# A change to a kernel

A Trainium2 kernel in Tile. Each change is traced through the code before it is run; then its result is given, and at the end why.

## The inputs

From the reference program:

~~~python
kernel_name = 'mk_adaln_d2_jaxref_r4_88abc0'
~~~

The reference program's inputs, by name, type and shape:

~~~text
L0_attn_hidden_states: float32 [16, 512, 256]
L0_attn_Wq: float32 [256, 256]
L0_attn_Wk: float32 [256, 256]
L0_attn_Wv: float32 [256, 256]
L0_attn_Wlr: float32 [32, 256]
L0_attn_Wg: float32 [256, 256]
L0_attn_Wo: float32 [256, 256]
L0_attn_cq: float32 [256, 4]
L0_attn_ck: float32 [256, 4]
L0_attn_cv: float32 [256, 4]
L0_attn_W_in_init: float32 [1, 4, 16, 16]
L0_attn_W_out_init: float32 [1, 4, 16, 16]
L0_attn_ln_g: float32 [16]
L0_attn_ln_b: float32 [16]
L0_ffn_U1: float32 [256, 64]
L0_ffn_V1: float32 [64, 1024]
L0_ffn_b1: float32 [1024]
L0_ffn_U2: float32 [1024, 64]
L0_ffn_V2: float32 [64, 256]
L0_ffn_b2: float32 [256]
L0_c: float32 [16, 256]
L0_wmod: float32 [256, 1536]
L1_attn_w_attn: float32 [768, 256]
L1_attn_w_proj: float32 [256, 256]
L1_ffn_W_r: float32 [256, 256]
L1_ffn_W_k: float32 [256, 256]
L1_ffn_W_v: float32 [256, 256]
L1_ffn_mu_r: float32 [256]
L1_ffn_mu_k: float32 [256]
L1_c: float32 [16, 256]
L1_wmod: float32 [256, 1536]
~~~

## The kernel

This version passes the check below. Parts that the changes do not touch are left out, as marked.

~~~python
import math
from contextlib import ExitStack
import numpy as np
import concourse.bass as bass
import concourse.tile as tile
from concourse import mybir
from concourse._compat import with_exitstack
F32 = mybir.dt.float32
BF16 = mybir.dt.bfloat16
AF = mybir.ActivationFunctionType
ALU = mybir.AluOpType
AX = mybir.AxisListType
PSUM = bass.MemoryType.PSUM
P = 128
B, T, C = 16, 512, 256
H, D, R = 16, 16, 4
CH = 16
TB = 128
NC = TB // CH
HB = 8
G = 4
NH = B // HB
NU = NH * (T // TB)
PT = 32
NPC = TB // PT
CPP = PT // CH
WIN, NGLOB = 64, 4
NKEY = WIN + TB
NS = 4
# ... lines 30 to 38 stand in the diff
    both[:, :P] = np.eye(P, dtype=np.float32)
    both[:, P:] = first[None, :]
    return both
def attention_masks():
    q = np.tile(np.arange(WIN), 2)[:, None]
    j = np.arange(TB)[None, :]
    inner = (j > q) & (j <= q + WIN)
# ... lines 46 to 50 left out
def parity_scales():
# ... lines 52 to 54 left out
    group, slot = ch // 32, ch % 32
    sel = -(slot[:, None] == np.arange(NS)[None, :]).astype(np.float32)
    k2, pair, _ = np.unravel_index(np.arange(32), (2, 4, NGLOB))
# ... lines 58 to 69 left out
    return np.ascontiguousarray(np.concatenate([p.astype(np.float32) for p in parts], 1))
@with_exitstack
def adaln_blocks(ctx: ExitStack, tc: tile.TileContext, a: dict, out: bass.AP):
    nc = tc.nc
    mul, add, sub = ALU.mult, ALU.add, ALU.subtract
# ... lines 75 to 90 stand in the diff
    def weight(name, rows, cols):
        t = ctile([P, rows // P, cols], f"w_{name}")
        nc.sync.dma_start(t, a[name].rearrange("(k p) m -> p k m", p=P))
        return t
    def plain(name, shape):
        t = ctile(shape, f"c_{name}")
        nc.sync.dma_start(t, a[name])
        return t
    w_qkv = [weight(n, C, C) for n in ("WqT", "WkT", "WvT")]
    conv_w = []
    for n in ("cq", "ck", "cv"):
        t = ctile([P, 2, 4], f"w_{n}")
        nc.sync.dma_start(t, a[n].rearrange("(k p) j -> p k j", p=P))
        nc.vector.tensor_scalar(t[:, :, 3:4], t[:, :, 3:4], 1.0, None, add)
        conv_w.append(t)
    w_lr = weight("WlrT", C, 2 * H)
    w_g = weight("WgT", C, C)
# ... lines 108 to 118 stand in the diff
    w_v = weight("W_vT", C, C)
    mu = plain("mu", [P, 2, 2])
    mu1 = ctile([P, 2, 2], "mu1")
    nc.vector.tensor_scalar(mu1, mu, -1.0, 1.0, mul, add)
    marks = plain("parity", [P, 8 + NS + 2 * 32 + C])
# ... lines 124 to 133 left out
    for b in range(HB):
        nc.sync.dma_start(w_init[b * H : (b + 1) * H], a["W_init"].rearrange("n (h x) -> h n x", h=H))
    mhalf = ctile([P, 1], "mhalf")
    nc.vector.memset(mhalf, -0.5)
    def rsqrt(x, n):
        nc.gpsimd.tensor_tensor(x, x, mhalf.to_broadcast([P, n]), ALU.pow)
    def log_sigmoid_tail(src, tmp):
# ... lines 141 to 146 stand in the diff
        nc.scalar.activation(tmp, tmp, AF.Exp)
    gates = dram.tile([4, B, C], F32, tag="gates", name="gates")
    mods = []
    with tc.tile_pool(name="mod", bufs=1) as mp:
# ... lines 151 to 157 left out
        for layer in range(2):
# ... lines 159 to 167 left out
            for n, part in enumerate((0, 1, 3, 4)):
                for half in range(2):
                    dst = pm[:, (2 * n + half) * B : (2 * n + half + 1) * B]
                    col = part * C + half * P
                    for k in range(2):
                        nc.tensor.matmul(
                            dst, lhsT=wm[:, k, col : col + P], rhs=cT[:, k, :], start=k == 0, stop=k == 1
# ... lines 175 to 179 left out
            pg = bank(f"pg{layer}")
# ... lines 181 to 188 left out
                    )
            mag = mp.tile([B, 2 * C], F32, tag="mag", name=f"mag{layer}")
            nc.scalar.activation(mag, pg[:B, :], AF.Abs)
            nc.vector.tensor_scalar(mag, mag, 0.25, None, ALU.max)
# ... lines 193 to 198 stand in the diff
            )
    tails = ctile([P, 6, B, 3], "tails")
    kglob = ctile([P, 2, B, 32], "kglob")
    nc.gpsimd.memset(kglob, 0.0)
    maxima = [ctile([P, P], f"maxima{n}") for n in range(2)]
# ... lines 204 to 211 stand in the diff
        return spilled[name]
# ... lines 213 to 220 stand in the diff
        mv = work.tile([P, G, 2], F32, tag="mv", name=f"mv_{tag}")
        for b in range(G):
            st = work.tile([P, 6], F32, tag="st", name=f"st_{tag}_{b}", bufs=4)
            nc.vector.bn_stats(st, x[:, b, :])
            nc.vector.bn_aggr(mv[:, b, :], st)
        rs = work.tile([P, G], F32, tag="rs", name=f"rs_{tag}")
        nc.gpsimd.tensor_scalar(rs, mv[:, :, 1], EPS, None, add)
        rsqrt(rs, G)
        for b2 in range(G // 2):
            pt = bank(f"pt_{tag}_{b2}")
            for n in range(2):
                b = 2 * b2 + n
                xn = work.tile([P, C], F32, tag="xn", name=f"xn_{tag}_{b}", bufs=2)
                nc.vector.tensor_scalar(xn, x[:, b, :], mv[:, b, 0:1], rs[:, b : b + 1], sub, mul)
                for k in range(2):
                    nc.tensor.transpose(pt[:, (2 * n + k) * P : (2 * n + k + 1) * P], xn[:, k * P : (k + 1) * P], ident)
            for n in range(2):
                b = 2 * b2 + n
                for k in range(2):
                    nc.scalar.activation(
                        hT[:, k, b, :],
                        pt[:, (2 * n + k) * P : (2 * n + k + 1) * P],
                        AF.Identity,
# ... lines 244 to 256 stand in the diff
    def place(u):
        return u % NH, u // NH
    def load_x(u, g, name):
        half, tb = place(u)
        b0 = half * HB + g * G
# ... lines 262 to 338 stand in the diff
        t = fw[:, 4 * half * XW : 4 * (half + 1) * XW]
        part = lambda n, m: t[:, n * XW : (n + m) * XW].rearrange("p (r d) -> p r d", d=D)
        return dict(w_in=part(0, 1), w_in1=part(1, 1), w_out=part(2, 1), w_outs=part(2, 2))
    fws = [fast(half) for half in range(NH)]
    for f in fws:
        for n, name in enumerate(("w_in", "w_out")):
            nc.vector.tensor_copy(f[name], w_init[:, n, :].rearrange("p (r d) -> p r d", d=D))
# ... lines 346 to 352 stand in the diff
        engine.tensor_tensor(pr, tok.unsqueeze(1).to_broadcast(every), w.unsqueeze(2).to_broadcast(every), mul)
        nc.vector.tensor_reduce(dst, pr, AX.X, add)
    def outer(half, engine, hid, tok, tag):
        pr = big(half, f"pd_{tag}").rearrange("p (r d t) -> p r d t", r=R, d=D)
        every = [P, R, D, CH]
        engine.tensor_tensor(pr, hid.unsqueeze(2).to_broadcast(every), tok.unsqueeze(1).to_broadcast(every), mul)
        return pr
    def exp_tokens(half, s, n, tag):
        mx = small(half, f"mx_{tag}", n)
# ... lines 362 to 364 left out
        nc.scalar.activation(e, e, AF.Exp, scale=1.0 / math.sqrt(D))
# ... lines 366 to 374 left out
        nc.scalar.activation(x, x, AF.Exp, scale=-0.5)
    def over_d(t):
        return t.unsqueeze(1).to_broadcast([P, D, PT])
    def sum_d(t, x, tag):
        nc.vector.tensor_reduce(t, x.rearrange("p d t -> p t d"), AX.X, add)
    def load_piece(u, pc):
        half = place(u)[0]
# ... lines 382 to 390 stand in the diff
        log_sigmoid_tail(lr, tmp)
        nc.vector.scalar_tensor_tensor(lr, lr, 0.0, tmp, ALU.max, add)
        s["lr"] = lr
        for n in "kq":
            sq = big(half, f"sq_{n}{tag}")[:, : D * PT].rearrange("p (d t) -> p d t", d=D)
            nc.scalar.activation(sq, s[n], AF.Square)
            ss = small(half, f"ss_{n}{tag}", PT)
            sum_d(ss, sq, tag)
            inverse_root(ss)
            nc.gpsimd.tensor_tensor(s[n], s[n], over_d(ss), mul)
        return s
    def recur(u, pc, c, s):
        half = place(u)[0]
        f = fws[half]
        tag = f"{u}_{pc}_{c}"
# ... lines 406 to 412 stand in the diff
        w_in, w_in1, w_out, w_outs = f["w_in"], f["w_in1"], f["w_out"], f["w_outs"]
        sc = small(half, f"scs{tag}", 2 * XW).rearrange("p (r t) -> p r t", r=R)
        scores(half, nc.vector, k, w_in, sc[:, :, :CH], f"k{tag}")
        scores(half, nc.vector, q, w_in, sc[:, :, CH:], f"q{tag}")
        p_out = exp_tokens(half, sc[:, :, :CH], R, f"k{tag}")
        mx = small(half, f"mr{tag}", 2 * CH)
# ... lines 419 to 460 left out
        po = upto
# ... lines 462 to 464 left out
    def finish_piece(u, pc, s):
        half = place(u)[0]
# ... lines 467 to 476 left out
        nc.vector.tensor_scalar(var, var, 1.0 / D, EPS, mul, add)
        inverse_root(var)
        nc.gpsimd.tensor_tensor(o, o, over_d(var), mul)
        nc.sync.dma_start(spilled[f"o{tag}"].rearrange("b h d t -> (b h) d t"), o)
    def finish_fast_weights(u, g, x):
# ... lines 482 to 490 stand in the diff
                    oT[:, k2, :, pc * PT : (pc + 1) * PT],
                    spilled[f"o{u}_{pc}"][gs, k2 * H // 2 : (k2 + 1) * H // 2].rearrange("b h d t -> (h d) b t"),
# ... lines 493 to 501 stand in the diff
                    nc.tensor.matmul(
                        po[:, n * C : (n + 1) * C],
                        lhsT=oT[:, k, 2 * b2 + n, :],
                        rhs=w_o[:, k, :],
# ... lines 506 to 558 stand in the diff
        if inner:
            mixed = stage.tile([P, G, C], F32, tag="mixed", name=f"mixed{i}_{g}", bufs=1)
            vglob = stage.tile([P, G, C], F32, tag="vglob", name=f"vglob{i}_{g}", bufs=1)[:32]
            nc.sync.dma_start(keys[:, :, :, :WIN], spilled[f"keys{i - NH}_{g}"])
            nc.sync.dma_start(mixed[:WIN], spilled[f"values{i - NH}_{g}"])
            nc.sync.dma_start(vglob, spilled[f"vglob{half}_{g}"])
        qs = stage.tile([P, 2, G, 2, 2, WIN], F32, tag="qs", name=f"qs{i}_{g}", bufs=1)
        for k2 in range(2):
            pp = bank(f"pq{i}_{g}_{k2}")
            for k in range(2):
                nc.tensor.matmul(
                    pp, lhsT=w_attn[:, k, k2 * P : (k2 + 1) * P], rhs=hf[k], start=k == 0, stop=k == 1
                )
            for par in range(2):
                nc.scalar.activation(
# ... lines 574 to 576 left out
                    scale=parity[:, par : par + 1],
                )
            pp = bank(f"pk{i}_{g}_{k2}")
            for k in range(2):
                nc.tensor.matmul(
                    pp, lhsT=w_attn[:, k, C + k2 * P : C + (k2 + 1) * P], rhs=hf[k], start=k == 0, stop=k == 1
                )
            nc.scalar.copy(keys[:, k2, :, WIN:], pp.rearrange("p (b t) -> p b t", b=G))
            if tb == 0:
                every = [P, G, 4, NGLOB]
                nc.gpsimd.tensor_tensor(
                    kglob[:, k2, gs, k2 * 16 : (k2 + 1) * 16].rearrange("p b (j g) -> p b j g", j=4),
                    keys[:, k2, :, WIN : WIN + NGLOB].unsqueeze(2).to_broadcast(every),
# ... lines 590 to 595 stand in the diff
                for k in range(2):
                    nc.tensor.matmul(
                        pv[:, n * C : (n + 1) * C],
                        lhsT=hT[:, k, 2 * b2 + n, :],
                        rhs=w_attn[:, k, 2 * C :],
# ... lines 601 to 603 left out
            nc.scalar.copy(values[:, 2 * b2 : 2 * b2 + 2, :].rearrange("p b c -> p (b c)"), pv)
        if inner:
            nc.sync.dma_start(mixed[WIN:], values[:WIN])
        if not last:
            nc.sync.dma_start(spill(f"keys{i}_{g}", [P, 2, G, WIN]), keys[:, :, :, TB:])
# ... lines 609 to 620 stand in the diff
        def add_mask(dst, query_first):
            m = masks[:, 0 if query_first else 3]
            if inner:
                m = m.unsqueeze(1).to_broadcast([P, NS, P])
            else:
                m = masks[:, 1:3] if query_first else masks[:, 4:6]
                m = m.unsqueeze(1).to_broadcast([P, 2, 2, P])
            nc.tensor.matmul(dst, lhsT=ident_bf, rhs=m, start=False, stop=True, skip_group_check=True)
        def mm(dst, lhsT, rhs, start=False):
# ... lines 630 to 643 stand in the diff
                        mm(sc[j][:, s * P : (s + 1) * P], q(k2, blk)[rows], window(b, k2, blk)[rows], s == 0)
                mx = maxima[b % 2]
                for j in range(4):
                    add_mask(sc[j], True)
                    nc.vector.tensor_reduce(
                        mx[:, 32 * j : 32 * j + NS], sc[j].rearrange("p (s k) -> p s k", s=NS), AX.X, ALU.max
                    )
                if inner:
                    sg = bank(f"sg{tag}")
                    for s, k2, blk in slots:
                        mm(sg[:, 16 * s : 16 * (s + 1)], q(k2, blk), kglob[:, k2, bb, 16 * k2 : 16 * (k2 + 1)], s == 0)
                    mg = work.tile([P, 16], F32, tag="mg", name=f"mg{tag}", bufs=2)
                    nc.vector.tensor_reduce(
                        mg, sg[:, :64].rearrange("p (x g) -> p x g", g=NGLOB), AX.X, ALU.max
# ... lines 658 to 668 stand in the diff
                        mm(st[j][:, s * P : (s + 1) * P], window(b, k2, blk)[rows], q(k2, blk)[rows], s == 0)
                for s, k2, blk in slots:
# ... lines 671 to 689 stand in the diff
                            for j in range(4):
                                cols = slice(k2 * P + 32 * j, k2 * P + 32 * (j + 1))
                                mm(dst[32 * j : 32 * (j + 1), k2 * 2 * P : (k2 + 1) * 2 * P], v[:, cols], pg, k2 == 0)
                for s, k2, blk in slots:
                    v = mixed if inner and blk == 0 else values
                    for j in range(4):
                        cols = slice(k2 * P + 32 * j, k2 * P + 32 * (j + 1))
# ... lines 697 to 702 left out
                for s, k2, blk in slots:
                    for j in range(4):
                        mm(
                            pz[32 * j : 32 * (j + 1), s * P : (s + 1) * P],
                            ones,
# ... lines 708 to 722 stand in the diff
                            po[:, n * C : (n + 1) * C],
                            lhsT=yT[:, k2, par].rearrange("p n t -> p (n t)"),
                            rhs=w_proj[:, k2, par, :],
# ... lines 726 to 738 stand in the diff
            else:
                nc.gpsimd.tensor_copy(hp[:, k, :, 0:1], hlast[:, k, gs, :])
        if tb < T // TB - 1:
            for k in range(2):
# ... lines 743 to 755 stand in the diff
                nc.tensor.matmul(
                    pk,
                    lhsT=w_k[:, k, k2 * P : (k2 + 1) * P],
                    rhs=xk[:, k].rearrange("p b t -> p (b t)"),
                    start=k == 0,
                    stop=k == 1,
                )
# ... lines 763 to 783 stand in the diff
                    nc.tensor.matmul(
                        pv[:, n * C : (n + 1) * C],
                        lhsT=ka[:, k, 2 * b2 + n, :],
                        rhs=w_v[:, k, :],
                        start=k == 0,
                        stop=k == 1,
                    )
# ... lines 791 to 841 stand in the diff
    I = {k: np.asarray(v) for k, v in inputs.items()}
    cont = np.ascontiguousarray
    arrays = {
        "x": cont(I["L0_attn_hidden_states"]),
# ... lines 846 to 853 left out
        "WoT": cont(I["L0_attn_Wo"].T),
        "cq": cont(I["L0_attn_cq"]),
        "ck": cont(I["L0_attn_ck"]),
        "cv": cont(I["L0_attn_cv"]),
        "W_init": cont(
            np.stack([I[f"L0_attn_W_{n}_init"][0].transpose(1, 0, 2).reshape(-1) for n in ("in", "out")])
# ... lines 860 to 870 stand in the diff
        "w_projT": cont(I["L1_attn_w_proj"].T),
        "W_rT": cont(I["L1_ffn_W_r"].T),
        "W_kT": cont(I["L1_ffn_W_k"].T),
        "W_vT": cont(I["L1_ffn_W_v"].T),
        "mu": cont(np.stack([I["L1_ffn_mu_r"], I["L1_ffn_mu_k"]]).reshape(2, 2, P).transpose(2, 0, 1)),
        "c1T": cont(I["L1_c"].T),
# ... lines 877 to 888 left out
~~~

## The check

Each version is built for the chip and then run in the instruction-level simulator with its race detector on. The run must end, and the outputs must be finite and agree with the reference within bounds. A version can fail by a data race, a semaphore race, a deadlock, NaN or inf, wrong values, a read of memory that it has not written, or a refusal by the build. The simulator fills memory that was never written with NaN and refuses most reads of bytes that still belong to an earlier tile. Tile gives a tile its slot at its first write; tiles of one tag take their slots in the order in which the code first writes them, while other ready work may be reordered; a deadlock over slots is found when the kernel is built.

## Change 1, to the kernel above

~~~diff
--- before.py
+++ after.py
@@ -30,9 +30,7 @@
 F, RANK = 1024, 64
 EPS = 1e-5
 FAR = -(2.0**100)
-GELU_C = 0.044715
-GELU_K = math.sqrt(2.0 / math.pi)
-SIG_FLOOR = 40.0
+STEPS = dict(recur=7, prepare=12, mlp=9, later=31)
 def fast_weights_constants():
     first = (np.arange(R * D * CH) % CH != 0).astype(np.float32)
     both = np.zeros((P, P + R * D * CH), np.float32)
@@ -75,16 +73,20 @@
     const = ctx.enter_context(tc.tile_pool(name="const", bufs=1))
     dram = ctx.enter_context(tc.tile_pool(name="dram", bufs=1, space=bass.MemoryType.DRAM))
     ps_w = ctx.enter_context(tc.tile_pool(name="ps_w", bufs=1, space=PSUM))
-    ps = ctx.enter_context(tc.tile_pool(name="ps", bufs=7, space=PSUM))
+    ps = ctx.enter_context(tc.tile_pool(name="ps", bufs=3, space=PSUM))
+    ps_a = ctx.enter_context(tc.tile_pool(name="ps_a", bufs=4, space=PSUM))
     nc.scalar.preload_act_table_set("natural_log_exp_and_others")
     def ctile(shape, name):
         return const.tile(shape, F32, tag=name, name=name)
     def bank(name):
         return ps.tile([P, 512], F32, tag="bank", name=name)
-    def t2k(name, shape=None):
-        return work.tile(shape or [P, 512], F32, tag="t2k", name=name, bufs=6)
-    def t4k(name, shape=None):
-        return work.tile(shape or [P, 1024], F32, tag="t4k", name=name, bufs=3)
+    def abank(name):
+        return ps_a.tile([P, 512], F32, tag="abank", name=name)
+    RING = dict(a=3, b=4, c=7)
+    def t2k(stream, name, shape=None):
+        return work.tile(shape or [P, 512], F32, tag=f"t2k_{stream}", name=name, bufs=RING[stream])
+    def t4k(stream, name, shape):
+        return work.tile(shape, F32, tag=f"t4k_{stream}", name=name, bufs=dict(b=1, c=2)[stream])
     blocks = ctile([P, P + R * D * CH], "blocks")
     nc.sync.dma_start(blocks, a["blocks"])
     ident, within = blocks[:, :P], blocks[:, P:]
@@ -108,11 +110,14 @@
     w_o = weight("WoT", C, C)
     ln_g = plain("ln_g", [P, 1])
     ln_b = plain("ln_b", [P, 1])
-    w_u1 = weight("U1", C, RANK)
-    w_v1 = plain("V1", [RANK, F])
+    w_u1 = weight("U1", C, 2 * RANK)
+    w_v1 = plain("V1", [P, F // 2 // P, P])
     b1 = plain("b1", [P, F // P])
     w_u2 = weight("U2", F, RANK)
-    w_v2 = plain("V2b", [RANK + 1, C])
+    w_v2 = plain("V2", [P, C])
+    b2_row = plain("b2", [1, C])
+    ones_row = ctile([1, P], "ones_row")
+    nc.vector.memset(ones_row, 1.0)
     w_attn = weight("w_attnT", C, 3 * C)
     w_r = weight("W_rT", C, C)
     w_k = weight("W_kT", C, C)
@@ -141,6 +146,22 @@
         nc.scalar.activation(tmp, src, AF.Abs)
         nc.scalar.activation(tmp, tmp, AF.Exp, scale=-1.0)
         nc.scalar.activation(tmp, tmp, AF.Ln, bias=1.0)
+    def run(burst, after):
+        last = None
+        with tc.high_priority():
+            for k, args in enumerate(burst):
+                ins = nc.scalar.activation(*args[0], **args[1])
+                for dep in after if k == 0 else [last]:
+                    sync = mybir.DependencyClass.Sync if k == 0 else mybir.DependencyClass.NoSync
+                    tc.add_manual_dep(
+                        ins.ins,
+                        dep.ins.name,
+                        mybir.DependencyInfo(sync, mybir.DependencyReason.DATA),
+                        reason="one load of the table",
+                    )
+                last = ins
+            back = nc.scalar.preload_act_table_set("natural_log_exp_and_others")
+            tc.keep_in_program_order(back)
     def sigmoid(src, tmp):
         log_sigmoid_tail(src, tmp)
         nc.vector.scalar_tensor_tensor(tmp, src, 0.0, tmp, ALU.min, sub)
@@ -193,6 +214,8 @@
             sgn = mp.tile([B, 2 * C], F32, tag="sgn", name=f"sgn{layer}")
             nc.vector.tensor_scalar(sgn, pg[:B, :], 0.0, 2.0, ALU.is_ge, mul)
             nc.vector.scalar_tensor_tensor(mag, sgn, -1.0, mag, add, mul)
+            if layer == 1:
+                nc.vector.tensor_scalar(mag[:, C:], mag[:, C:], 0.5, None, mul)
             nc.sync.dma_start(
                 gates[2 * layer : 2 * layer + 2].rearrange("n b c -> b n c"),
                 mag.rearrange("b (n c) -> b n c", n=2),
@@ -204,8 +227,6 @@
     for m in maxima:
         nc.gpsimd.memset(m, 0.0)
     hlast = ctile([P, 2, B, 1], "hlast")
-    q_bias = ctile([RANK + 1, G * TB], "q_bias")
-    nc.vector.memset(q_bias[RANK : RANK + 1, :], 1.0)
     spilled = {}
     def spill(name, shape):
         spilled[name] = dram.tile(shape, F32, tag=name, name=name)
@@ -213,8 +234,8 @@
     stage = ctx.enter_context(tc.tile_pool(name="stage", bufs=2))
     work = ctx.enter_context(tc.tile_pool(name="work", bufs=2))
     rec = ctx.enter_context(tc.tile_pool(name="rec", bufs=2))
-    def hidden(name, cols=TB):
-        t = work.tile([P, 2 * G * (TB + 1)], F32, tag="hT", name=name, bufs=2)
+    def hidden(stream, name, cols=TB):
+        t = work.tile([P, 2 * G * (TB + 1)], F32, tag=f"hT_{stream}", name=name, bufs=1)
         return t[:, : 2 * G * cols].rearrange("p (k b t) -> p k b t", k=2, b=G)
     def norm_T(x, g, layer, which, b0, tag, hT):
         m = mods[layer]
@@ -244,13 +265,14 @@
                         scale=m[:, 2 * which + 1, k, b0 + g * G + b : b0 + g * G + b + 1],
                         bias=m[:, 2 * which, k, b0 + g * G + b : b0 + g * G + b + 1],
                     )
-    def load_gate(n, b, tag):
-        gt = work.tile([P, 2, C], F32, tag="gate", name=f"gate_{tag}", bufs=2)
+            yield
+    def load_gate(stream, n, b, tag):
+        gt = work.tile([P, 2, C], F32, tag=f"gate_{stream}", name=f"gate_{tag}", bufs=2)
         src = gates[n, b : b + 2, :]
         nc.sync.dma_start(gt, src.partition_broadcast(P))
         return gt.rearrange("p b c -> p (b c)")
-    def gated_residual(x, b2, po, gt, tag):
-        up = t2k(f"up_{tag}")
+    def gated_residual(stream, x, b2, po, gt, tag):
+        up = t2k(stream, f"up_{tag}")
         nc.vector.tensor_tensor(up, po, gt, mul)
         xs = x[:, 2 * b2 : 2 * b2 + 2, :].rearrange("p b c -> p (b c)")
         nc.gpsimd.tensor_tensor(xs, xs, up, add)
@@ -262,77 +284,81 @@
         x = stage.tile([P, G, C], F32, tag="x", name=name, bufs=3)
         nc.sync.dma_start(x, a["x"][b0 : b0 + G, tb * TB : (tb + 1) * TB, :].rearrange("b t c -> t b c"))
         return x
-    def prepare(u):
+    def prepare(u, g):
         half, tb = place(u)
         b0 = half * HB
+        if g == 0:
+            for pc in range(NPC):
+                for n in "qkvo":
+                    spill(f"{n}{u}_{pc}", [HB, H, D, PT])
+                spill(f"lr{u}_{pc}", [HB, H, 2, PT])
+        gs = slice(g * G, (g + 1) * G)
+        x = load_x(u, g, f"xa{u}_{g}")
+        hT = hidden("a", f"hTa{u}_{g}")
+        yield from norm_T(x, g, 0, 0, b0, f"a{u}_{g}", hT)
+        hf = [hT[:, k].rearrange("p b t -> p (b t)") for k in range(2)]
+        pp = bank(f"plr{u}_{g}")
+        for k in range(2):
+            nc.tensor.matmul(pp[: 2 * H, :], lhsT=w_lr[:, k, :], rhs=hf[k], start=k == 0, stop=k == 1)
+        lrT = t2k("a", f"lrT{u}_{g}", [P, G, TB])[: 2 * H]
+        nc.scalar.copy(lrT.rearrange("p b t -> p (b t)"), pp[: 2 * H, :])
         for pc in range(NPC):
-            for n in "qkvo":
-                spill(f"{n}{u}_{pc}", [HB, H, D, PT])
-            spill(f"lr{u}_{pc}", [HB, H, 2, PT])
-        for g in range(2):
-            gs = slice(g * G, (g + 1) * G)
-            x = load_x(u, g, f"xa{u}_{g}")
-            hT = hidden(f"hTa{u}_{g}")
-            norm_T(x, g, 0, 0, b0, f"a{u}_{g}", hT)
-            hf = [hT[:, k].rearrange("p b t -> p (b t)") for k in range(2)]
-            pp = bank(f"plr{u}_{g}")
-            for k in range(2):
-                nc.tensor.matmul(pp[: 2 * H, :], lhsT=w_lr[:, k, :], rhs=hf[k], start=k == 0, stop=k == 1)
-            lrT = t2k(f"lrT{u}_{g}", [P, G, TB])[: 2 * H]
-            nc.scalar.copy(lrT.rearrange("p b t -> p (b t)"), pp[: 2 * H, :])
-            for pc in range(NPC):
-                nc.sync.dma_start(
-                    spilled[f"lr{u}_{pc}"][gs].rearrange("b h j t -> (h j) b t"),
-                    lrT[:, :, pc * PT : (pc + 1) * PT],
-                )
-            for n in range(3):
-                for k2 in range(2):
-                    tg = tails[:, 2 * n + k2, b0 + g * G : b0 + (g + 1) * G, :]
-                    tag = f"{u}_{n}_{k2}_{g}"
-                    pp = bank(f"pp{tag}")
-                    for k in range(2):
-                        nc.tensor.matmul(
-                            pp,
-                            lhsT=w_qkv[n][:, k, k2 * P : (k2 + 1) * P],
-                            rhs=hf[k],
-                            start=k == 0,
-                            stop=k == 1,
-                        )
-                    ppb = pp.rearrange("p (b t) -> p b t", b=G)
-                    xp = work.tile([P, G, TB + 3], F32, tag="xp", name=f"xp{tag}", bufs=2)
-                    if tb == 0:
-                        nc.gpsimd.memset(xp[:, :, 0:3], 0.0)
-                    else:
-                        nc.gpsimd.tensor_copy(xp[:, :, 0:3], tg)
-                    nc.scalar.copy(xp[:, :, 3:], ppb)
-                    if tb < T // TB - 1:
-                        nc.gpsimd.tensor_copy(tg, xp[:, :, TB:])
-                    y = t2k(f"y{tag}", [P, G, TB])
-                    nc.scalar.activation(y, ppb, AF.Copy, scale=conv_w[n][:, k2, 3:4])
-                    for j in range(3):
-                        nc.vector.scalar_tensor_tensor(
-                            y, xp[:, :, j : j + TB], conv_w[n][:, k2, j : j + 1], y, mul, add
-                        )
-                    s = t2k(f"s{tag}", [P, G, TB])
-                    sigmoid(y, s)
-                    nc.gpsimd.tensor_tensor(s, s, y, mul)
-                    for pc in range(NPC):
-                        nc.sync.dma_start(
-                            spilled[f"{'qkv'[n]}{u}_{pc}"][gs, k2 * H // 2 : (k2 + 1) * H // 2].rearrange(
-                                "b h d t -> (h d) b t"
-                            ),
-                            s[:, :, pc * PT : (pc + 1) * PT],
-                        )
-            gT = spill(f"gT{u}_{g}", [P, 2, G * TB])
+            nc.sync.dma_start(
+                spilled[f"lr{u}_{pc}"][gs].rearrange("b h j t -> (h j) b t"),
+                lrT[:, :, pc * PT : (pc + 1) * PT],
+            )
+        for n in range(3):
+            ys, convs = [], []
             for k2 in range(2):
-                pp = bank(f"pgate{u}_{k2}_{g}")
+                tg = tails[:, 2 * n + k2, b0 + g * G : b0 + (g + 1) * G, :]
+                tag = f"{u}_{n}_{k2}_{g}"
+                pp = bank(f"pp{tag}")
                 for k in range(2):
                     nc.tensor.matmul(
-                        pp, lhsT=w_g[:, k, k2 * P : (k2 + 1) * P], rhs=hf[k], start=k == 0, stop=k == 1
-                    )
-                gsb = t2k(f"gsb{u}_{k2}_{g}")
-                nc.scalar.copy(gsb, pp)
-                nc.sync.dma_start(gT[:, k2], gsb)
+                        pp,
+                        lhsT=w_qkv[n][:, k, k2 * P : (k2 + 1) * P],
+                        rhs=hf[k],
+                        start=k == 0,
+                        stop=k == 1,
+                    )
+                ppb = pp.rearrange("p (b t) -> p b t", b=G)
+                xp = work.tile([P, G, TB + 3], F32, tag="xp", name=f"xp{tag}", bufs=2)
+                if tb == 0:
+                    nc.gpsimd.memset(xp[:, :, 0:3], 0.0)
+                else:
+                    nc.gpsimd.tensor_copy(xp[:, :, 0:3], tg)
+                nc.scalar.copy(xp[:, :, 3:], ppb)
+                if tb < T // TB - 1:
+                    nc.gpsimd.tensor_copy(tg, xp[:, :, TB:])
+                y = t2k("a", f"y{tag}", [P, G, TB])
+                nc.scalar.activation(y, ppb, AF.Copy, scale=conv_w[n][:, k2, 3:4])
+                for j in range(3):
+                    ins = nc.vector.scalar_tensor_tensor(
+                        y, xp[:, :, j : j + TB], conv_w[n][:, k2, j : j + 1], y, mul, add
+                    )
+                ys.append(y)
+                convs.append(ins)
+                yield
+            run([((y, y, AF.Silu), {}) for y in ys], convs)
+            for k2, y in enumerate(ys):
+                for pc in range(NPC):
+                    nc.sync.dma_start(
+                        spilled[f"{'qkv'[n]}{u}_{pc}"][gs, k2 * H // 2 : (k2 + 1) * H // 2].rearrange(
+                            "b h d t -> (h d) b t"
+                        ),
+                        y[:, :, pc * PT : (pc + 1) * PT],
+                    )
+            yield
+        gT = spill(f"gT{u}_{g}", [P, 2, G * TB])
+        for k2 in range(2):
+            pp = bank(f"pgate{u}_{k2}_{g}")
+            for k in range(2):
+                nc.tensor.matmul(
+                    pp, lhsT=w_g[:, k, k2 * P : (k2 + 1) * P], rhs=hf[k], start=k == 0, stop=k == 1
+                )
+            gsb = t2k("a", f"gsb{u}_{k2}_{g}")
+            nc.scalar.copy(gsb, pp)
+            nc.sync.dma_start(gT[:, k2], gsb)
     XW = R * D
     fw = ps_w.tile([P, 512], F32, tag="fw", name="fw")
     def fast(half):
@@ -346,7 +372,7 @@
     def small(half, name, n):
         return rec.tile([P, n], F32, tag=f"s{n}_{half}", name=name, bufs={XW: 5, 2 * XW: 3}.get(n, 4))
     def big(half, name):
-        return rec.tile([P, R * D * CH], F32, tag=f"prod_{half}", name=name, bufs=4)
+        return rec.tile([P, R * D * CH], F32, tag="prod", name=name, bufs=5)
     def scores(half, engine, tok, w, dst, tag):
         pr = big(half, f"sc_{tag}").rearrange("p (r t d) -> p r t d", r=R, t=CH)
         every = [P, R, CH, D]
@@ -382,9 +408,9 @@
         tag = f"{u}_{pc}"
         s = {}
         for n in "kvq":
-            s[n] = rec.tile([P, D, PT], F32, tag=f"dt_{n}", name=f"dt_{n}{tag}", bufs=4)
+            s[n] = rec.tile([P, D, PT], F32, tag=f"dt_{n}_{half}", name=f"dt_{n}{tag}", bufs=1)
             nc.sync.dma_start(s[n], spilled[f"{n}{u}_{pc}"].rearrange("b h d t -> (b h) d t"))
-        lr = rec.tile([P, 2, PT], F32, tag="lr", name=f"lr{tag}", bufs=3)
+        lr = rec.tile([P, 2, PT], F32, tag=f"lr_{half}", name=f"lr{tag}", bufs=1)
         nc.sync.dma_start(lr, spilled[f"lr{u}_{pc}"].rearrange("b h j t -> (b h) j t"))
         nc.scalar.activation(lr, lr, AF.Copy, bias=0.001)
         tmp = small(half, f"lrt{tag}", 2 * PT).rearrange("p (j t) -> p j t", j=2)
@@ -406,7 +432,7 @@
         cs = slice(c * CH, (c + 1) * CH)
         k_dt, v_dt, q_dt, lr = s["k"][:, :, cs], s["v"][:, :, cs], s["q"][:, :, cs], s["lr"]
         lr_in, lr_out = lr[:, 0, c * CH : c * CH + 1], lr[:, 1, c * CH : c * CH + 1]
-        tok = rec.tile([P, 3, CH, D], F32, tag="tok", name=f"tok{tag}", bufs=3)
+        tok = rec.tile([P, 3, CH, D], F32, tag=f"tok_{half}", name=f"tok{tag}", bufs=1)
         for n, x in enumerate((k_dt, q_dt, v_dt)):
             nc.scalar.copy(tok[:, n], x.rearrange("p d t -> p t d"))
         k, q, v = (tok[:, n] for n in range(3))
@@ -482,9 +508,10 @@
         half, tb = place(u)
         b0 = half * HB
         gs = slice(g * G, (g + 1) * G)
-        gT = t4k(f"gT{u}_{g}", [P, 2, G * TB])
-        nc.sync.dma_start(gT, spilled[f"gT{u}_{g}"])
-        oT = t4k(f"oT{u}_{g}", [P, 2, G, TB])
+        gT = [t2k("b", f"gT{u}_{g}_{k2}") for k2 in range(2)]
+        for k2 in range(2):
+            nc.sync.dma_start(gT[k2], spilled[f"gT{u}_{g}"][:, k2])
+        oT = t4k("b", f"oT{u}_{g}", [P, 2, G, TB])
         for pc in range(NPC):
             for k2 in range(2):
                 nc.sync.dma_start(
@@ -493,9 +520,12 @@
                 )
         of = oT.rearrange("p k b t -> p (k b t)")
         nc.scalar.activation(of, of, AF.Identity, scale=ln_g, bias=ln_b)
-        nc.gpsimd.tensor_tensor(of, of, gT.rearrange("p k t -> p (k t)"), mul)
+        for k2 in range(2):
+            ok = oT[:, k2].rearrange("p b t -> p (b t)")
+            nc.gpsimd.tensor_tensor(ok, ok, gT[k2], mul)
+        yield
         for b2 in range(2):
-            gt = load_gate(0, b0 + g * G + 2 * b2, f"a{u}_{g}_{b2}")
+            gt = load_gate("b", 0, b0 + g * G + 2 * b2, f"a{u}_{g}_{b2}")
             po = bank(f"pwo{u}_{g}_{b2}")
             for n in range(2):
                 for k in range(2):
@@ -506,53 +536,54 @@
                         start=k == 0,
                         stop=k == 1,
                     )
-            gated_residual(x, b2, po, gt, f"a{u}_{g}_{b2}")
+            gated_residual("b", x, b2, po, gt, f"a{u}_{g}_{b2}")
+            yield
     def low_rank_ffn(i, g, x):
         b0 = place(i)[0] * HB
-        hT = hidden(f"hTb{i}_{g}")
-        norm_T(x, g, 0, 1, b0, f"b{i}_{g}", hT)
+        hT = hidden("b", f"hTb{i}_{g}")
+        yield from norm_T(x, g, 0, 1, b0, f"b{i}_{g}", hT)
         pp = bank(f"pP{i}_{g}")
         for k in range(2):
+            nc.tensor.matmul(pp, lhsT=w_u1[:, k, :], rhs=hT[:, k].rearrange("p b t -> p (b t)"), start=k == 0, stop=k == 1)
+        pT = t2k("b", f"PT{i}_{g}")
+        evac = nc.scalar.copy(pT, pp)
+        yield
+        pq = bank(f"pQ{i}_{g}")
+        burst, zs = [], []
+        with tc.high_priority():
+            for f in range(F // P):
+                rows = slice(RANK * (f % 2), RANK * (f % 2 + 1))
+                ph = abank(f"ph{i}_{g}_{f}")
+                nc.tensor.matmul(ph, lhsT=w_v1[rows, f // 2, :], rhs=pT[rows], start=True, stop=True)
+                z = work.tile([P, 512], F32, tag="z", name=f"z{i}_{g}_{f}", bufs=3)
+                burst.append(((z, ph, AF.Gelu_apprx_tanh), dict(bias=b1[:, f : f + 1])))
+                zs.append(z)
+        run(burst, [evac])
+        for f in range(F // P):
+            rows = slice(RANK * (f % 2), RANK * (f % 2 + 1))
             nc.tensor.matmul(
-                pp[:RANK, :], lhsT=w_u1[:, k, :], rhs=hT[:, k].rearrange("p b t -> p (b t)"), start=k == 0, stop=k == 1
+                pq[rows], lhsT=w_u2[:, f, :], rhs=zs[f], start=f < 2, stop=f >= F // P - 2, skip_group_check=True
             )
-        pT = t2k(f"PT{i}_{g}")[:RANK]
-        nc.scalar.copy(pT, pp[:RANK, :])
-        pq = bank(f"pQ{i}_{g}")
-        for f in range(F // P):
-            tag = f"{i}_{g}_{f}"
-            ph = bank(f"ph{tag}")
-            nc.tensor.matmul(ph, lhsT=w_v1[:, f * P : (f + 1) * P], rhs=pT, start=True, stop=True)
-            xg = t2k(f"xg{tag}")
-            nc.scalar.activation(xg, ph, AF.Identity, bias=b1[:, f : f + 1])
-            z = t2k(f"z{tag}")
-            nc.scalar.activation(z, ph, AF.Square, bias=b1[:, f : f + 1])
-            nc.vector.scalar_tensor_tensor(z, z, 1.0 / GELU_C, xg, add, mul)
-            scale = -2.0 * GELU_K * GELU_C
-            nc.gpsimd.tensor_scalar(z, z, 3e38, SIG_FLOOR / scale, ALU.min, ALU.max)
-            nc.scalar.activation(z, z, AF.Exp, scale=scale)
-            nc.scalar.activation(z, z, AF.Ln, bias=1.0)
-            nc.scalar.activation(z, z, AF.Exp, scale=-1.0)
-            nc.gpsimd.tensor_tensor(z, z, xg, mul)
-            nc.tensor.matmul(pq[:RANK, :], lhsT=w_u2[:, f, :], rhs=z, start=f == 0, stop=f == F // P - 1)
-        qT = q_bias
-        nc.scalar.copy(qT[:RANK, :], pq[:RANK, :])
+        yield
+        qT = t2k("b", f"QT{i}_{g}")
+        nc.scalar.copy(qT, pq)
         for b2 in range(2):
-            gt = load_gate(1, b0 + g * G + 2 * b2, f"b{i}_{g}_{b2}")
+            gt = load_gate("b", 1, b0 + g * G + 2 * b2, f"b{i}_{g}_{b2}")
             po = bank(f"pv2{i}_{g}_{b2}")
             for n in range(2):
                 b = 2 * b2 + n
-                nc.tensor.matmul(
-                    po[:, n * C : (n + 1) * C], lhsT=qT[:, b * TB : (b + 1) * TB], rhs=w_v2, start=True, stop=True
-                )
-            gated_residual(x, b2, po, gt, f"b{i}_{g}_{b2}")
+                dst = po[:, n * C : (n + 1) * C]
+                nc.tensor.matmul(dst, lhsT=qT[:, b * TB : (b + 1) * TB], rhs=w_v2, start=True, stop=False)
+                nc.tensor.matmul(dst, lhsT=ones_row, rhs=b2_row, start=False, stop=True)
+            gated_residual("b", x, b2, po, gt, f"b{i}_{g}_{b2}")
+            yield
     def window_attention(i, g, x):
         half, tb = place(i)
         b0 = half * HB
         gs = slice(b0 + g * G, b0 + (g + 1) * G)
         inner, last = tb > 0, tb == T // TB - 1
-        hT = hidden(f"hTc{i}_{g}")
-        norm_T(x, g, 1, 0, b0, f"c{i}_{g}", hT)
+        hT = hidden("c", f"hTc{i}_{g}")
+        yield from norm_T(x, g, 1, 0, b0, f"c{i}_{g}", hT)
         hf = [hT[:, k].rearrange("p b t -> p (b t)") for k in range(2)]
         keys = stage.tile([P, 2, G, NKEY], F32, tag="keys", name=f"keys{i}_{g}", bufs=1)
         values = stage.tile([P, G, C], F32, tag="values", name=f"values{i}_{g}", bufs=1)
@@ -590,6 +621,7 @@
                     rowgrp.unsqueeze(1).unsqueeze(3).to_broadcast(every),
                     mul,
                 )
+            yield
         for b2 in range(G // 2):
             pv = bank(f"pvv{i}_{g}_{b2}")
             for n in range(2):
@@ -609,12 +641,13 @@
             nc.sync.dma_start(spill(f"values{i}_{g}", [WIN, G, C]), values[WIN:])
         if tb == 0:
             vg = spill(f"vglob{half}_{g}", [32, G, C])
-            zero = t4k(f"zero{i}_{g}")[:32]
+            zero = t4k("c", f"zero{i}_{g}", [P, G * C])[:32]
             nc.gpsimd.memset(zero, 0.0)
             nc.sync.dma_start(vg.rearrange("r b c -> r (b c)"), zero)
             for n in range(8):
                 cols = slice(32 * n, 32 * (n + 1))
                 nc.sync.dma_start(vg[NGLOB * n : NGLOB * (n + 1), :, cols], values[:NGLOB, :, cols])
+        yield
         def window(b, k2, blk):
             lo = WIN * blk if inner else WIN
             return keys[:, k2, b, lo : lo + TB]
@@ -630,14 +663,14 @@
             nc.tensor.matmul(dst, lhsT=lhsT, rhs=rhs, start=start, stop=False, skip_group_check=True)
         slots = [(s, s // 2, s % 2) for s in range(NS)]
         for b2 in range(G // 2):
-            gt = load_gate(2, b0 + g * G + 2 * b2, f"c{i}_{g}_{b2}")
-            po = bank(f"pproj{i}_{g}_{b2}")
+            gt = load_gate("c", 2, b0 + g * G + 2 * b2, f"c{i}_{g}_{b2}")
+            outs = []
             for n in range(2):
                 b = 2 * b2 + n
                 bb = b0 + g * G + b
                 tag = f"{i}_{g}_{b}"
                 q = lambda k2, blk: qs[:, k2, b, blk].rearrange("p e t -> p (e t)")
-                sc = [bank(f"sc{tag}_{j}") for j in range(4)]
+                sc = [abank(f"sc{tag}_{j}") for j in range(4)]
                 for s, k2, blk in slots:
                     for j in range(4):
                         rows = slice(32 * j, 32 * (j + 1))
@@ -658,11 +691,12 @@
                     )
                     mv = mx.rearrange("p (j x) -> p j x", j=4)[:, :, :NS]
                     nc.vector.tensor_tensor(mv, mv, mg.rearrange("p (s j) -> p j s", s=NS), ALU.max)
+                yield
                 pt = bank(f"pmx{tag}")
                 nc.tensor.transpose(pt[:, :P], mx, ident)
-                mxT = work.tile([P, P], F32, tag="mxT", name=f"mxT{tag}", bufs=2)
+                mxT = work.tile([P, P], F32, tag="mxT", name=f"mxT{tag}", bufs=1)
                 nc.scalar.copy(mxT, pt[:, :P])
-                st = [bank(f"st{tag}_{j}") for j in range(4)]
+                st = [abank(f"st{tag}_{j}") for j in range(4)]
                 for s, k2, blk in slots:
                     for j in range(4):
                         rows = slice(32 * j, 32 * (j + 1))
@@ -671,19 +705,20 @@
                     for j in range(4):
                         rows = slice(32 * j, 32 * (j + 1))
                         mm(st[j][:, s * P : (s + 1) * P], sel[rows, s : s + 1].to_broadcast([32, P]), mxT[rows])
+                yield
                 pT = []
                 for j in range(4):
                     add_mask(st[j], False)
-                    pT.append(t2k(f"pT{tag}_{j}"))
+                    pT.append(t2k("c", f"pT{tag}_{j}"))
                     nc.scalar.activation(pT[j], st[j], AF.Exp)
-                py, pz = bank(f"py{tag}"), bank(f"pz{tag}")
+                py, pz = abank(f"py{tag}"), abank(f"pz{tag}")
                 if inner:
                     tg = bank(f"tg{tag}")
                     for k2 in range(2):
                         mm(tg[:32, : 2 * P], kglob[:, k2, bb], qs[:, k2, b].rearrange("p n e t -> p (n e t)"), k2 == 0)
                     for blk in range(2):
                         mm(tg[:32, blk * P : (blk + 1) * P], selg[:, blk], mxT)
-                    pg = work.tile([32, 2 * P], F32, tag="pg", name=f"pg{tag}", bufs=2)
+                    pg = work.tile([32, 2 * P], F32, tag="pg", name=f"pg{tag}", bufs=1)
                     nc.scalar.activation(pg, tg[:32, : 2 * P], AF.Exp)
                     for dst, v in ((py, vglob[:, b]), (pz, ones_g)):
                         for k2 in range(2):
@@ -708,15 +743,20 @@
                             pT[j][:, s * P : (s + 1) * P],
                             s == 0 and not inner,
                         )
-                rs = t2k(f"rs{tag}")
+                yield
+                rs = t2k("c", f"rs{tag}")
                 nc.scalar.activation(rs, pz, AF.Ln)
                 nc.scalar.activation(rs, rs, AF.Exp, scale=-1.0)
-                yT = t2k(f"yT{tag}", [P, 2, 2, 2, WIN])
+                yT = t2k("c", f"yT{tag}", [P, 2, 2, 2, WIN])
                 halves = lambda t: t.rearrange("p (k n e t) -> p k n e t", k=2, n=2, e=2)
                 for k2 in range(2):
                     nc.vector.tensor_tensor(
                         yT[:, k2].rearrange("p e n t -> p n e t"), halves(py)[:, k2], halves(rs)[:, k2], mul
                     )
+                outs.append(yT)
+                yield
+            po = bank(f"pproj{i}_{g}_{b2}")
+            for n, yT in enumerate(outs):
                 for k2 in range(2):
                     for par in range(2):
                         nc.tensor.matmul(
@@ -726,13 +766,14 @@
                             start=k2 == 0 and par == 0,
                             stop=k2 == 1 and par == 1,
                         )
-            gated_residual(x, b2, po, gt, f"c{i}_{g}_{b2}")
+            gated_residual("c", x, b2, po, gt, f"c{i}_{g}_{b2}")
+            yield
     def channel_mix(i, g, x):
         half, tb = place(i)
         b0 = half * HB
         gs = slice(b0 + g * G, b0 + (g + 1) * G)
-        hp = hidden(f"hp{i}_{g}", TB + 1)
-        norm_T(x, g, 1, 1, b0, f"d{i}_{g}", hp[:, :, :, 1:])
+        hp = hidden("c", f"hp{i}_{g}", TB + 1)
+        yield from norm_T(x, g, 1, 1, b0, f"d{i}_{g}", hp[:, :, :, 1:])
         for k in range(2):
             if tb == 0:
                 nc.gpsimd.memset(hp[:, k, :, 0:1], 0.0)
@@ -743,13 +784,14 @@
                 nc.gpsimd.tensor_copy(hlast[:, k, gs, :], hp[:, k, :, TB:])
         mixed = []
         for n in range(2):
-            mx = t4k(f"mix{n}_{i}_{g}", [P, 2, G, TB])
+            mx = t4k("c", f"mix{n}_{i}_{g}", [P, 2, G, TB])
             for k in range(2):
                 nc.scalar.activation(mx[:, k], hp[:, k, :, :TB], AF.Copy, scale=mu1[:, n, k : k + 1])
                 nc.vector.scalar_tensor_tensor(mx[:, k], hp[:, k, :, 1:], mu[:, n, k : k + 1], mx[:, k], mul, add)
             mixed.append(mx)
+            yield
         xr, xk = mixed
-        ka = t4k(f"ka{i}_{g}", [P, 2, G, TB])
+        ka = hidden("c", f"ka{i}_{g}")
         for k2 in range(2):
             pk = bank(f"pka{i}_{g}_{k2}")
             for k in range(2):
@@ -763,21 +805,27 @@
             kf = ka[:, k2].rearrange("p b t -> p (b t)")
             nc.scalar.activation(kf, pk, AF.Relu)
             nc.gpsimd.tensor_tensor(kf, kf, kf, mul)
+        yield
+        sgs, prs, after = [], [], []
         for b2 in range(2):
-            gt = load_gate(3, b0 + g * G + 2 * b2, f"d{i}_{g}_{b2}")
             pr = bank(f"pr{i}_{g}_{b2}")
             for n in range(2):
                 for k in range(2):
-                    nc.tensor.matmul(
+                    ins = nc.tensor.matmul(
                         pr[:, n * C : (n + 1) * C],
                         lhsT=xr[:, k, 2 * b2 + n, :],
                         rhs=w_r[:, k, :],
                         start=k == 0,
                         stop=k == 1,
                     )
-            sg = t2k(f"sg{i}_{g}_{b2}")
-            sigmoid(pr, sg)
-            nc.gpsimd.tensor_tensor(sg, sg, gt, mul)
+            sgs.append(t2k("c", f"sg{i}_{g}_{b2}"))
+            prs.append(pr)
+            after.append(ins)
+        run([((sg, pr, AF.Tanh), dict(scale=0.5)) for sg, pr in zip(sgs, prs)], after)
+        yield
+        for b2, sg in enumerate(sgs):
+            gt = load_gate("c", 3, b0 + g * G + 2 * b2, f"d{i}_{g}_{b2}")
+            nc.vector.scalar_tensor_tensor(sg, sg, 1.0, gt, add, mul)
             pv = bank(f"pkv{i}_{g}_{b2}")
             for n in range(2):
                 for k in range(2):
@@ -791,51 +839,54 @@
             nc.vector.tensor_tensor(sg, pv, sg, mul)
             xs = x[:, 2 * b2 : 2 * b2 + 2, :].rearrange("p b c -> p (b c)")
             nc.gpsimd.tensor_tensor(xs, xs, sg, add)
+            yield
         nc.sync.dma_start(
             out[b0 + g * G : b0 + (g + 1) * G, tb * TB : (tb + 1) * TB, :].rearrange("b t c -> t b c"), x
         )
-    def rest(u):
-        for g in range(2):
-            x = load_x(u, g, f"x{u}_{g}")
-            finish_fast_weights(u, g, x)
-            low_rank_ffn(u, g, x)
-            window_attention(u, g, x)
-            channel_mix(u, g, x)
     def chain(half):
         for u in range(half, NU, NH):
-            piece = load_piece(u, 0)
             for m in range(NPC):
-                ahead = None
+                piece = load_piece(u, m)
                 for c in range(CPP):
                     yield from recur(u, m, c, piece)
-                    if c == 0 and m + 1 < NPC:
-                        ahead = load_piece(u, m + 1)
                     if c == CPP - 1:
                         finish_piece(u, m, piece)
-                    yield "chunk"
-                piece = ahead
-    def advance(it):
-        for step in it:
-            if step == "chunk":
-                return
-            yield
-    prepare(0)
+                    yield
     chains = [chain(half) for half in range(NH)]
-    for u in range(NU + 1):
-        live = [chains[v % NH] for v in (u, u - 1) if 0 <= v < NU]
-        for _ in range(NC // 2):
-            turns = [advance(it) for it in live]
-            if len(turns) > 1:
-                for _ in range(3):
-                    next(turns[0], None)
-            done = False
-            while not done:
-                done = all([next(t, True) for t in turns])
-        if u > 1:
-            rest(u - 2)
-        if u + 1 < NU:
-            prepare(u + 1)
-    rest(NU - 1)
+    rows_x = {}
+    def mlp(j):
+        u, g = divmod(j, 2)
+        x = rows_x[j] = load_x(u, g, f"x{u}_{g}")
+        yield from finish_fast_weights(u, g, x)
+        yield from low_rank_ffn(u, g, x)
+    def later(j):
+        u, g = divmod(j, 2)
+        x = rows_x.pop(j)
+        yield from window_attention(u, g, x)
+        yield from channel_mix(u, g, x)
+    def weave(streams):
+        done = [0] * len(streams)
+        left = set(range(len(streams)))
+        while left:
+            s = min(left, key=lambda s: ((done[s] + 0.5) / streams[s][0], s))
+            steps, stream = streams[s]
+            done[s] += 1
+            if next(stream, left) is left or (stream in chains and done[s] == steps):
+                left.discard(s)
+    NJ = 2 * NU
+    for j in range(2):
+        for _ in prepare(*divmod(j, 2)):
+            pass
+    for h in range(NJ + 5):
+        u = h // 2
+        streams = [(2 * STEPS["recur"], chains[v % NH]) for v in (u, u - 1) if 0 <= v < NU]
+        for j in (2, 3) if h == 0 else (h + 3,):
+            if j < NJ:
+                streams.append((STEPS["prepare"], prepare(*divmod(j, 2))))
+        for f, j in ((mlp, h - 4), (later, h - 5)):
+            if 0 <= j < NJ:
+                streams.append((STEPS[f.__name__], f(j)))
+        weave(streams)
 def kernel(**inputs):
     import concourse.bacc as _bacc
     from concourse.bass_utils import run_bass_kernel_spmd as _run
@@ -860,11 +911,12 @@
         ),
         "ln_g": cont(np.tile(I["L0_attn_ln_g"], P // D)[:, None]),
         "ln_b": cont(np.tile(I["L0_attn_ln_b"], P // D)[:, None]),
-        "U1": cont(I["L0_ffn_U1"]),
-        "V1": cont(I["L0_ffn_V1"]),
+        "U1": cont(np.concatenate([I["L0_ffn_U1"]] * 2, 1)),
+        "V1": cont(I["L0_ffn_V1"].reshape(RANK, -1, 2, P).transpose(2, 0, 1, 3).reshape(P, -1, P)),
         "b1": cont(I["L0_ffn_b1"].reshape(F // P, P).T),
         "U2": cont(I["L0_ffn_U2"]),
-        "V2b": cont(np.concatenate([I["L0_ffn_V2"], I["L0_ffn_b2"][None, :]], 0)),
+        "V2": cont(np.concatenate([I["L0_ffn_V2"]] * 2, 0)),
+        "b2": cont(I["L0_ffn_b2"][None, :]),
         "c0T": cont(I["L0_c"].T),
         "wmod0": cont(I["L0_wmod"]),
         "w_attnT": cont(I["L1_attn_w_attn"].T),
~~~

### Trace

1. The diff, hunk by hunk.
- Constants: the GELU constants go, `STEPS` arrives.
- PSUM: `ps` drops from 7 to 3 bufs and `ps_a` (tag `abank`) gets 4. `t2k`/`t4k` become per-stream rings.
- Weights: `U1` doubled, `V1` repacked, `V2` stacked twice, with `b2` and `ones_row` new. `q_bias` goes.
- `run`: a chained activation burst, then a table preload kept in program order.
- Gates: layer 1's second gate is halved.
- `hidden`: tag `hT_{stream}`, bufs=1 (was `hT`, bufs=2).
- `norm_T`, `prepare`, the FFN, attention and channel mix become generators.
- Recurrence tiles: `prod` 5 shared, `dt`, `lr` and `tok` one per half.
- Driver: `weave` over chains, `prepare`, `mlp` and `later`.
- Host arrays match the new weights.

2. PSUM total: `fw` 1 bank, `bank` 3, `abank` 4, which is 8. The Trainium skill gives 8 banks per partition, so this fits exactly.

3. SBUF growth per partition.
- Added: rings 24 to 40 KiB (+16), `z` +6, `hT` 8256 to 12384 bytes (+4), gates +4.
- Removed: `prod` 32 to 20 KiB (−12), `dt` −12, `tok` −3, `mxT`/`pg` −1.5, `lr` −0.25.
- Constants: `U1` +0.5, `V1` −2, `b2` and `ones_row` +1.5, `q_bias` −2.
The net is slightly below zero, so space is no new concern.

4. FFN arithmetic. `w_u1` has 128 columns, so `pT` holds P twice, on partitions 0–63 and 64–127. For block f, `w_v1[rows, f // 2, :]` with rows 64*(f%2) is V1 block 2*(f//2)+f%2 = f, because the host reshapes to (RANK, 4, 2, P) and puts the parity first. Even f accumulates in `pq[0:64]` and odd f in `pq[64:128]`. `start=f < 2` starts each half once, and the halves lie in different quadrants, which the skill's PSUM page gives separate zero regions. Stacked `V2` sums both halves, and `ones_row` × `b2_row` adds the bias with start=False. These values close.

5. Tanh gate: sigmoid(v) = 0.5*(1+tanh(v/2)). The code computes `(sg + 1) * gt`, and the 0.5 sits in `mag[:, C:]` of layer 1, which is gate 3. Closes.

6. Could the `abank` tag deadlock between attention's `st` and the FFN's `ph`? `st` takes all 4 slots and is held across a yield; its Exp is traced later. FFN yields: 3 in `finish_fast_weights`, 2 in `norm_T`, 1 after `pT`, so the burst is step 7, with key 6.5/9 = 0.722. Attention: 5 steps first, then sc/st/pz/outs per batch and one projection per pair. `st` is steps 7, 11, 16 and 20. Step 22 has key 21.5/31 = 0.694 and step 23 has 22.5/31 = 0.726. The burst falls between them, when `py` and `pz` have all their readers traced. In the burst, `ph4` waits for Gelu 0, and `z3` for the `pq` matmul of f=0; these can proceed in turn. Closes.

7. `pq` stays in `bank` from key 0.722 to step 8 at 0.833. The printed other `bank` tiles are read in their own step, and two slots remain. Closes.

8. Driver order. Unit u's chain runs at h=2u..2u+3, `mlp(2u)` at 2u+4, and `later` one h afterwards. `prepare(4)` runs at h=1 and `prepare(5)` at h=2, before chain 2 at h=4. 14 steps × 4 = 56 needs 7 steps per chunk; `recur`'s yields are in left-out lines, so that count stays unconfirmed.

9. Now h=0: `for j in (2, 3) if h == 0 else (h + 3,)`. Two streams enter one weave: `prepare(1, 0)` and `prepare(1, 1)`, both with 12 steps. The key is `((done[s] + 0.5) / streams[s][0], s)`, so ties alternate them: step 1 of g=0, step 1 of g=1, step 2 of g=0, and so on. The preliminary loop over j=0,1 is sequential and harmless.

10. Which tiles does each hold throughout? `hT = hidden("a", f"hTa{u}_{g}")` gives both the tag `hT_a`, with `bufs=1`. `hTa1_0` is first written in step 1 (`nc.scalar.activation(hT[:, k, b, :], ...)`) and last read in step 12 by the `pgate1_*_0` matmuls with `rhs=hf[k]`. `hTa1_1` is first written in g=1's step 1, traced long before those readers. It needs the only slot, so it must wait for g=0's step 12.

11. Can g=0 run ahead to step 12 while g=1 waits? Follow the tag `bank`. First writes in code order are:
- steps 1–2: pt(g0), pt(g1), pt(g0), pt(g1);
- step 3 of g0: `plr1_0`, then `pp1_0_0_0`;
- step 3 of g1: `plr1_1`, then `pp1_0_0_1`;
- step 4 of g0: `pp1_0_1_0`.
Tiles of one tag are first written in code order, so `pp1_0_1_0` comes after `plr1_1`. But `plr1_1` reads `hTa1_1`, which waits on the `hT_a` slot. That slot is freed only after `pgate1_1_0`, whose bank comes after `pp1_0_1_0` in the same order.

12. The cycle is: `hTa1_1` write → release of `hTa1_0` → `pgate1_*_0` matmuls → first write of `plr1_1` in tag order → `hTa1_1` write. Does reordering ready work break it? No: `plr1_1` is never ready, and tag order holds back the later `bank` tiles.

13. Is there another escape, such as the chain supplying a slot? No: `hT_a` belongs only to `prepare`. The tag `t2k_a` repeats the same trap: g=1's `lrT` precedes g=0's second `y`. From h=1 on only one `prepare` runs per weave, so the fault is confined to h=0, but h=0 always runs.

14. Weighing. The arithmetic, PSUM count, space and the `st`/`ph` interleaving close. The two interleaved `prepare` streams over one `hT_a` slot form a cycle independent of timing. The forecast is a slot deadlock found when the kernel is built.

Verdict before the run: it deadlocks (chance of passing: 8 in 100).

### Result

The version deadlocked.

~~~text
DeadlockException: Deadlock detected!
Tile gate_b0_0_0_3497 (needed by I-3498, InstDMACopy from kernel.py::272) is waiting for a slot of tag 'gate_b' of pool 'work' (bufs=2); all of that tag's slots are held by gate_a0_0_0_3026, gate_a0_0_1_3109.
Tile gate_d0_0_0_4997 (needed by I-4998, InstDMACopy from kernel.py::272) is waiting for a slot of tag 'gate_c' of pool 'work' (bufs=2); all of that tag's slots are held by gate_c0_0_0_3902, gate_c0_0_1_4358.
Tile hTa1_1_732 (needed by I-758, InstActivation from kernel.py::261) is waiting for a slot of tag 'hT_a' of pool 'work' (bufs=1); all of that tag's slots are held by hTa1_0_700.
Tile xn_a2_0_2_1323 (needed by I-1324, InstTensorScalarPtr from kernel.py::255) is waiting for a slot of tag 'xn' of pool 'work' (bufs=2); all of that tag's slots are held by xn_a2_0_0_1297, xn_a2_0_1_1301.
Tile xa3_1_2937 (needed by I-2938, InstDMACopy from kernel.py::285) is waiting for a slot of tag 'x' of pool 'stage' (bufs=3); all of that tag's slots are held by xa2_0_1277, xa2_1_1713, xa3_0_2335.
Tile mv_a3_0_2338 (needed by I-2341, InstBNStatsAggregate from kernel.py::246) is waiting for a slot of tag 'mv' of pool 'work' (bufs=2); all of that tag's slots are held by mv_a2_0_1280, mv_a2_1_1716.
Tile xp1_0_1_1_884 (needed by I-885, InstMemset from kernel.py::327) is waiting for a slot of tag 'xp' of pool 'work' (bufs=2); all of that tag's slots are held by xp1_0_0_1_852, xp1_0_1_0_872.
Tile oT0_1_3790 (needed by I-3791, InstDMACopy from kernel.py::517) is waiting for a slot of tag 't4k_b' of pool 'work' (bufs=1); all of that tag's slots are held by oT0_0_2975.
Tile dt_k0_3_2266 (needed by I-2267, InstDMACopy from kernel.py::412) is waiting for a slot of tag 'dt_k_0' of pool 'rec' (bufs=1); all of that tag's slots are held by dt_k0_2_1664.
Tile lr0_3_2272 (needed by I-2273, InstDMACopy from kernel.py::414) is waiting for a slot of tag 'lr_0' of pool 'rec' (bufs=1); all of that tag's slots are held by lr0_2_1670.
[cut]
~~~

## Trying a fix

Steps 9 to 12 found it: hTa1_1 waits for the one hT_a slot (bufs=1), held by hTa1_0. The xp line shows xp1_0_1_1 behind xp1_0_0_1 and xp1_0_1_0. The message is cut; a repair must serialize these two prepare streams.

~~~diff
--- before.py
+++ after.py
@@ -875,5 +875,5 @@
                 left.discard(s)
     NJ = 2 * NU
-    for j in range(2):
+    for j in range(3):
         for _ in prepare(*divmod(j, 2)):
             pass
@@ -881,5 +881,5 @@
         u = h // 2
         streams = [(2 * STEPS["recur"], chains[v % NH]) for v in (u, u - 1) if 0 <= v < NU]
-        for j in (2, 3) if h == 0 else (h + 3,):
+        for j in (h + 3,):
             if j < NJ:
                 streams.append((STEPS["prepare"], prepare(*divmod(j, 2))))
~~~

Job 2 is now traced to its end before the weave, and h=0 weaves job 3 alone, so every hT_a reader precedes the next writer. Both jobs still precede chain 1 at h=2. No tile or byte is added. At most two norms overlap, which fits mv's two slots. The left-out recurrence lines, with five shared prod slots, and the Gelu burst's abank turns remain the risk of a hidden second fault. Chance of passing: 80 in 100.

The patched version passed the check.

The pass confirms that tracing job 2 before the weave cures the fault, though the patched version was not run on a chip. The try's "a repair must serialize" is too strong: more slots for `hT_a` and `t2k_a` might serve at the cost of space, which is not run. The patch gives up weaving job 2 with chain 0's steps; chaining both jobs in one stream inside `weave` would likely keep that.

## Why change 1 failed

The deciding rule is the one in the stated check: tiles of one tag are first written in code order, so a tile waiting for its slot holds back later tiles of every tag in which it or its dependents come first. Before the change, `prepare` traced g=0 to its end before g=1, and `hT` had `bufs=2`, so no first write of an `hT` tile needed a reader traced after it.

On a chip. The build stops while the instructions are being ordered, so no program exists and nothing reaches a chip.

The trace in hindsight. The forecast was right, and steps 9 to 12 decided it. Step 13 holds, since only h=0 wove two `prepare` streams. The trace never examined `x`, a tag that `prepare` shares with the residual stream; the patched version leaves its three slots as they were and passes, so that wait was downstream. Step 8 left the yields of `recur` open, and the pass does not prove their count.

To carry over. When a change weaves two instances of one generator, check each tag that both write: if one instance holds the slots that the other waits for, and a tile that depends on the waiting one comes, on another shared tag, before a tile that the holder needs in order to finish, first writes in code order close a cycle.
